# Gated cross-attention followed by a mixture-of-experts feed-forward with top-4 routing

A Trainium2 kernel in raw Bass, and a series of changes to it. Each change is traced through the code, then its result is given.

The kernel handles 8 groups of 512 token rows; each engine has its own instruction stream, and counting semaphores order every shared access. The attention of group g + 1 is interleaved, by the `SLOT` table, with the 18 experts of group g. Attention products rotate through three PSUM banks guarded by `bank_full` and `bank_free`, and each product runs as three float32r passes over high and low halves. Before the loop, expert weights are staged through `gel` and `x_out`, split by the scalar engine and Pool; in the loop `x_out` carries a group's rows from `body_head` to the store in `body_tail`. Pool raises some semaphores at the start, so that the first waits on them find a count.

## The inputs

The reference program's inputs, by name, type and shape:

~~~text
x: float32 [16, 256, 256]
ctx_1024: float32 [16, 77, 256]
fside_Bx16xSxS2_0: float32 [16, 16, 256, 77]
fside_SxS2_0: float32 [256, 77]
mask_BxS2_bf0: bool [16, 77]
g_xattn: float32 [1]
g_ffn: float32 [1]
L0_xattn_Wq: float32 [256, 256]
L0_xattn_bq: float32 [256]
L0_xattn_Wk: float32 [256, 256]
L0_xattn_bk: float32 [256]
L0_xattn_Wv: float32 [256, 256]
L0_xattn_bv: float32 [256]
L0_xattn_Wo: float32 [256, 256]
L0_xattn_bo: float32 [256]
L0_ffn_shared_up: float32 [2, 128, 256]
L0_ffn_shared_down: float32 [2, 256, 128]
L0_ffn_routed_up: float32 [16, 128, 256]
L0_ffn_routed_down: float32 [16, 256, 128]
L0_ffn_router_w: float32 [16, 256]
~~~

## The kernel

This version passes the check below. Parts that the changes do not touch are left out, as marked.

~~~python
from contextlib import ExitStack
import concourse.bass as bass
from concourse import mybir
F32 = mybir.dt.float32
FR = mybir.dt.float32r
U8 = mybir.dt.uint8
U32 = mybir.dt.uint32
ALU = mybir.AluOpType
ACT = mybir.ActivationFunctionType
X = mybir.AxisListType.X
B, T, E = 16, 256, 256
H, D, S = 16, 16, 77
N_SHARED, N_ROUTED, TOP_K, HID = 2, 16, 4, 128
NE = N_SHARED + N_ROUTED
LN_EPS = 1e-5
SCALE = D ** -0.5
P = 128
TOK = 512
G = B * T // TOK
TILES = TOK // P
BPG = TOK // T
C = E // P
HPC = H // C
QH = 4
QN = H // QH
QW = QH * S
HS = H * S
NCH = -(-HS // P)
HSP = NCH * P
SPLIT = -(-HPC * S // P)
FIRST2 = HPC * S // P
NSLOT = SPLIT + NCH - FIRST2
HB = 3
LAG = 2
CTX = B * S
HI, LO = 0, 1
PASSES = ((HI, HI), (HI, LO), (LO, HI))
NBANK = 3
def att_units():
    u = [("XT", 0), ("XT", 1), ("Q", 0), ("Q", 1)]
    for step in ("S0", "S1", "PT0", "S2", "PT1", "PV0", "S3", "PT2", "PT3", "PV1"):
        k = {"S": QN, "P": 3}[step[0]] if step[:2] != "PV" else 1
        u += [(step, i) for i in range(k)]
    return u + [("O", 0), ("O", 1), ("X2", 0), ("X2", 1), ("R", 0), ("RT", 0), ("GT", 0)]
UNITS = att_units()
BANK = {u: i % NBANK for i, u in enumerate(UNITS)}
USE = {u: i // NBANK for i, u in enumerate(UNITS)}
USES = [sum(1 for u in UNITS if BANK[u] == k) for k in range(NBANK)]
KW = [412, 410, 410]
K_UNITS = [(m, sum(KW[:i]), KW[i]) for m in range(C) for i in range(len(KW))]
V_UNITS = B // 2
CTX_UNITS = len(K_UNITS) + V_UNITS
CTX_USES = [len(range(k, CTX_UNITS, NBANK)) for k in range(NBANK)]
def full_count(u, n):
    return n * USES[BANK[u]] + (CTX_USES[BANK[u]] + USE[u] + 1)
V_PIECES = []
# ... lines 57 to 64 left out
SLOT = {"LN1": 0, "XT": 1, "Q": 2, "S0": 3, "S1": 4, "N0": 4, "N1": 5, "PT0": 6, "S2": 6, "PT1": 7, "N2": 7,
        "PV0": 8, "S3": 8, "PT2": 9, "N3": 9, "PT3": 11, "PV1": 12, "O": 13, "LN2": 13, "X2": 15, "R": 15,
        "RT": 16, "GATE": 16, "GT": 17}
WP = NE // 2
ROUTER_STEPS = 18
def block_program(nc, x, ctxT, mask, attn_mask, g_x, g_f, wkvT, wqoT, bqk, bo, bv, wffn, wr, ident_c, pick_c, iota_c,
                  out):
    with ExitStack() as es:
        def sb(name, shape, dt=F32):
            return es.enter_context(nc.sbuf_tensor(name, shape, dt))
        def sem(name):
            return es.enter_context(nc.semaphore(name))
        k_scr = nc.dram_tensor("k_scr", [2, C, P, CTX], F32, kind="Internal").ap()
        v_scr = nc.dram_tensor("v_scr", [B, S, 2, E], F32, kind="Internal").ap()
        x1_scr = nc.dram_tensor("x1_scr", [G, P, TILES * E], F32, kind="Internal").ap()
        w_ffn = sb("w_ffn", [P, 2, NE, 4 * P], FR)
        w_qo = sb("w_qo", [P, 2, 2, C * E], FR)
        w_rt = sb("w_rt", [P, 2, C * N_ROUTED], FR)
        pick = sb("pick", [P, N_ROUTED, P], FR)
        k_blk = sb("k_blk", [P, 2, C, HPC * S], FR)
        v_blk = sb("v_blk", [P, 2, NSLOT, P], FR)
# ... lines 86 to 97 left out
        ident = sb("ident", [P, P])
        pick_f = sb("pick_f", [P, N_ROUTED])
        iota = sb("iota", [P, N_ROUTED])
        am = sb("am", [P, 2, S])
        mask_u = sb("mask_u", [P, BPG * S], U8)
# ... lines 103 to 106 left out
        bv_b = sb("bv_b", [P, E])
        wr_f = sb("wr_f", [P, C * N_ROUTED])
        g_raw = sb("g_raw", [P, 2])
        g_tan = sb("g_tan", [P, 2])
# ... lines 111 to 121 left out
        r_rcp = sb("r_rcp", [P, TILES])
        r_exp = sb("r_exp", [P, TILES, N_ROUTED])
        r_prob = sb("r_prob", [P, TILES, N_ROUTED])
        r_top = sb("r_top", [P, TILES, 8])
        r_idx = sb("r_idx", [P, TILES, 8], U32)
        r_idf = sb("r_idf", [P, TILES, 8])
        r_eq = sb("r_eq", [P, TILES, N_ROUTED, TOP_K])
        r_sel = sb("r_sel", [P, TILES, N_ROUTED])
        gate2 = sb("gate2", [P, TILES, 2 * N_ROUTED])
        ctx_raw = scr[:, :, 0:CTX]
        ctx_t = [p_t[:, l, :, :].rearrange("p k n -> p (k n)")[:, 0:C * CTX].rearrange("p (c n) -> p c n", c=C)
# ... lines 133 to 137 left out
        kv_raw = x_res
        qo_raw = x_out
        lg_t = scr[0:N_ROUTED, 1, 0:TOK]
        ffn_t = scr[:, 0, 0:C * TOK].rearrange("p (c n) -> p c n", c=C)
        w_stage = [gel[:, :, :].rearrange("p a n -> p (a n)"), x_out[:, :, :].rearrange("p a n -> p (a n)")]
        banks = [es.enter_context(nc.psum_tensor(f"bank{k}", [P, 512], F32)) for k in range(NBANK)]
        up_ps = [es.enter_context(nc.psum_tensor(f"up_ps{k}", [P, 512], F32)) for k in range(2)]
        dn_ps = [es.enter_context(nc.psum_tensor(f"dn_ps{k}", [P, 512], F32)) for k in range(C)]
        gt_ps = es.enter_context(nc.psum_tensor("gt_ps", [P, 512], F32))
        bank_full = [sem(f"bank_full{k}") for k in range(NBANK)]
        bank_free = [sem(f"bank_free{k}") for k in range(NBANK)]
        consts_in, ctx_in, kv_in, qo_in, small_in = (sem(s) for s in (
            "consts_in", "ctx_in", "kv_in", "qo_in", "small_in"))
        ctx_hi, ctx_lo, kv_hi, kv_lo, qo_hi, qo_lo = (sem(s) for s in (
            "ctx_hi", "ctx_lo", "kv_hi", "kv_lo", "qo_hi", "qo_lo"))
        k_hi, v_hi, v_lo = (sem(s) for s in ("k_hi", "v_hi", "v_lo"))
        k_stored = [sem("k_stored0"), sem("k_stored1")]
        v_stored = [sem("v_stored0"), sem("v_stored1")]
        w_in = [sem("w_in0"), sem("w_in1")]
        w_hi, w_lo, zeroed, picked, tan_done, tbo_done = (sem(s) for s in (
            "w_hi", "w_lo", "zeroed", "picked", "tan_done", "tbo_done"))
        x_loaded, mask_loaded, mask_neg, mask_ready = (sem(s) for s in (
            "x_loaded", "mask_loaded", "mask_neg", "mask_ready"))
        ln_stats, ln_aggr, ln_var, ln_rstd, xn_ready, xr_ready = (sem(s) for s in (
            "ln_stats", "ln_aggr", "ln_var", "ln_rstd", "xn_ready", "xr_ready"))
        xt_hi, q_hi, pt_hi, ot_hi = (sem(s) for s in ("xt_hi", "q_hi", "pt_hi", "ot_hi"))
        kblk_loaded, vblk_loaded = sem("kblk_loaded"), sem("vblk_loaded")
        max_done, shifted, exp_done, sum_done, rden_done, p_ready = (sem(s) for s in (
            "max_done", "shifted", "exp_done", "sum_done", "rden_done", "p_ready"))
        router, r_exped = sem("router"), sem("r_exped")
        x2_hi, x2_lo = sem("x2_hi"), sem("x2_lo")
        up_full, up_read, gate_full, gated, h_hi, h_lo, down_done = (sem(s) for s in (
            "up_full", "up_read", "gate_full", "gated", "h_hi", "h_lo", "down_done"))
        ffn_read, fout_full, fout_added = sem("ffn_read"), sem("fout_full"), sem("fout_added")
        xo_loaded, x1_stored, out_stored = sem("xo_loaded"), sem("x1_stored"), sem("out_stored")
        x_v = x.rearrange("(g t p) e -> g p t e", t=TILES, p=P)
        out_v = out.rearrange("(g t p) e -> g p t e", t=TILES, p=P)
        x1_v = x1_scr.rearrange("g p (t e) -> g p t e", t=TILES)
        mask_v = mask.rearrange("(g b) s -> g (b s)", b=BPG)
        def f32(ap):
            return ap.bitcast(F32)
        def bc_mid(ap, k):
            return ap.unsqueeze(1).to_broadcast([ap.shape[0], k, ap.shape[1]])
        def bc_last(ap, k):
            return ap.unsqueeze(2).to_broadcast([ap.shape[0], ap.shape[1], k])
        def bank(u):
            return banks[BANK[u]]
        block = es.enter_context(nc.Block())
        @block.sync
        def _(sp):
            def load_blocks_k(b, filled_by, count):
                if filled_by is not None:
                    sp.wait_ge(zeroed, 5)
                    sp.wait_ge(bank_full[BANK[filled_by]], count)
                for h8 in range(HPC):
                    sp.dma_start(f32(k_blk[D * h8:D * h8 + D, :, :, S * h8:S * h8 + S]).rearrange("p l c s -> p (l c) s"),
                                 k_scr[:, :, D * h8:D * h8 + D, bass.ds(b * S, S)].rearrange("l c p s -> p (l c) s"))\
                        .then_inc(kblk_loaded, 16)
            def load_blocks_v(b, filled_by, count):
                if filled_by is not None:
                    sp.wait_ge(zeroed, 5)
                    sp.wait_ge(bank_full[BANK[filled_by]], count)
                v_b = v_scr[bass.ds(b, 1)].rearrange("o s l e -> (o s) l e")
                for h, s0, n, slot, p0 in V_PIECES:
                    c0 = D * (h % HPC)
                    sp.dma_start(f32(v_blk[p0:p0 + n, :, slot, c0:c0 + D]),
                                 v_b[s0:s0 + n, :, D * h:D * h + D]).then_inc(vblk_loaded, 16)
# ... lines 205 to 223 left out
            for i in range(V_UNITS):
                sp.wait_ge(v_lo, i + 1)
                for j in range(2):
                    sp.dma_start(v_scr[2 * i + j], f32(v_st[0:S, :, i % 2, j * E:(j + 1) * E])).then_inc(v_stored[i % 2], 16)
            def load_w(p):
                if p == 1:
                    sp.wait_ge(qo_lo, 1)
                if p >= 2:
                    sp.wait_ge(w_lo, p - 1)
                sp.dma_start(w_stage[p % 2], wffn[:, p * 2 * 512:(p + 1) * 2 * 512]).then_inc(w_in[p % 2], 16)
            load_w(0)
            load_w(1)
            for k in range(2):
                sp.wait_ge(k_stored[k], 16 * (len(K_UNITS) // 2))
            for k in range(2):
                sp.wait_ge(v_stored[k], 32 * (V_UNITS // 2))
            sp.wait_ge(zeroed, 5)
            load_blocks_k(0, None, 0)
            load_blocks_v(0, None, 0)
            for p in range(2, WP):
                load_w(p)
            load_blocks_k(1, ("S1", QN - 1), full_count(("S1", QN - 1), 0))
            load_blocks_v(1, ("PV0", 0), full_count(("PV0", 0), 0))
            sp.wait_ge(bank_free[BANK[("O", 1)]], full_count(("O", 1), 0))
            sp.dma_start(x1_v[0], x_res[:, :, :]).then_inc(x1_stored, 16)
            def body_head(g, n):
                sp.wait_ge(x1_stored, 16 * g + 16)
                sp.wait_ge(zeroed, 5)
                sp.wait_ge(out_stored, 16 * g + 16)
                sp.dma_start(x_out[:, :, :], x1_v[bass.ds(g, 1)].rearrange("o p t e -> (o p) t e"))\
                    .then_inc(xo_loaded, 16)
            def body_tail(g):
                sp.wait_ge(zeroed, 5)
                sp.wait_ge(fout_added, 2 * g + 4)
                sp.dma_start(out_v[bass.ds(g, 1)].rearrange("o p t e -> (o p) t e"), x_out[:, :, :])\
                    .then_inc(out_stored, 16)
            with sp.Fori(0, G - 1) as g:
                n = g + 1
                sp.wait_ge(xr_ready, n)
                sp.wait_ge(zeroed, 5)
                sp.wait_ge(xn_ready, 8 * n - 4)
                sp.dma_start(x_in[:, :, :], x_v[bass.ds(n, 1)].rearrange("o p t e -> (o p) t e"))\
                    .then_inc(x_loaded, 16)
                sp.wait_ge(zeroed, 5)
# ... lines 268 to 272 left out
                load_blocks_k(2 * n, u, full_count(u, g))
                u = ("PV1", 0)
                load_blocks_v(2 * n, u, full_count(u, g))
                u = ("S1", QN - 1)
                load_blocks_k(2 * n + 1, u, full_count(u, n))
                u = ("PV0", 0)
                load_blocks_v(2 * n + 1, u, full_count(u, n))
                u = ("O", 1)
                sp.wait_ge(zeroed, 5)
                sp.wait_ge(bank_free[BANK[u]], full_count(u, n))
                sp.dma_start(x1_v[bass.ds(n, 1)].rearrange("o p t e -> (o p) t e"), x_res[:, :, :])\
                    .then_inc(x1_stored, 16)
                body_tail(g)
            body_head(G - 1, G)
            body_tail(G - 1)
            sp.wait_ge(out_stored, 16 * G + 16)
            sp.wait_ge(x1_stored, 16 * G)
        @block.scalar
        def _(act):
            act.wait_ge(ctx_in, 16)
            for c in range(C):
                nc.scalar.activation(ctx_t[HI][:, c, :], ctx_raw[:, c, :], ACT.Copy).then_inc(ctx_hi, 1)
            act.wait_ge(kv_in, 16)
            nc.scalar.activation(w_kv[:, HI, :, :].rearrange("p a n -> p (a n)"),
                                 kv_raw[:, :, :].rearrange("p a n -> p (a n)"), ACT.Copy).then_inc(kv_hi, 1)
            act.wait_ge(qo_in, 16)
            nc.scalar.activation(w_qo[:, HI, :, :].rearrange("p a n -> p (a n)"),
                                 qo_raw[:, :, :].rearrange("p a n -> p (a n)"), ACT.Copy).then_inc(qo_hi, 1)
            act.wait_ge(small_in, 7 * 16)
            nc.scalar.activation(w_rt[:, HI, :], wr_f[:, :], ACT.Copy).then_inc(qo_hi, 1)
            nc.scalar.activation(g_tan[:, :], g_raw[:, :], ACT.Tanh).then_inc(tan_done, 1)
            for i, (m, off, w) in enumerate(K_UNITS):
                act.wait_ge(bank_full[i % NBANK], i // NBANK + 1)
                if i >= 2:
                    act.wait_ge(k_stored[i % 2], 16 * (i // 2))
                nc.scalar.activation(k_st[:, HI, i % 2, 0:w], banks[i % NBANK][:, 0:w], ACT.Identity,
                                     bias=b_qk[:, C + m:C + m + 1]).then_inc(k_hi, 1)
            for i in range(V_UNITS):
                k = len(K_UNITS) + i
                act.wait_ge(bank_free[k % NBANK], k // NBANK + 1)
                if i >= 2:
                    act.wait_ge(v_stored[i % 2], 32 * (i // 2))
                nc.scalar.activation(v_st[0:S, HI, i % 2, :],
                                     v_f[0:S, 2 * (i % 2):2 * (i % 2) + 2, :].rearrange("p a n -> p (a n)"),
                                     ACT.Copy).then_inc(v_hi, 1)
            def split_w(p):
                act.wait_ge(w_in[p % 2], 16 * (p // 2 + 1))
                nc.scalar.activation(w_ffn[:, HI, 2 * p:2 * p + 2, :].rearrange("p a n -> p (a n)"), w_stage[p % 2],
                                     ACT.Copy).then_inc(w_hi, 1)
            def take_xt(step, n, k):
                for c in range(C):
                    act.wait_ge(bank_full[BANK[(step, c)]], full_count((step, c), n))
                    nc.scalar.activation(xo_t[:, HI, c, :], bank((step, c))[:, :], ACT.Copy).then_inc(xt_hi, 1)
            def take_q(n):
                for m in range(C):
                    act.wait_ge(bank_full[BANK[("Q", m)]], full_count(("Q", m), n))
                    nc.scalar.activation(q_t[:, HI, m, :], bank(("Q", m))[:, :], ACT.Identity,
                                         bias=b_qk[:, m:m + 1]).then_inc(q_hi, 1)
            def exps(t, n):
                act.wait_ge(shifted, 4 * n + t + 1)
                nc.scalar.activation(scr[:, t % 2, 0:HS], scr[:, t % 2, 0:HS], ACT.Exp).then_inc(exp_done, 1)
            def take_pt(t, n):
                for i in range(3):
                    u = (f"PT{t}", i)
                    k = min(4, NCH - 4 * i)
                    act.wait_ge(bank_full[BANK[u]], full_count(u, n))
                    nc.scalar.activation(p_t[:, HI, 4 * i:4 * i + k, P * (t % 2):P * (t % 2) + P],
                                         bank(u)[:, 0:k * P].rearrange("p (k n) -> p k n", k=k),
                                         ACT.Copy).then_inc(pt_hi, 1)
            def take_o(j, n):
                u = (f"PV{j}", 0)
                act.wait_ge(bank_full[BANK[u]], full_count(u, n))
                nc.scalar.activation(xo_t[:, HI, :, T * j:T * j + T], bank(u)[:, :].rearrange("p (c n) -> p c n", c=C),
                                     ACT.Copy).then_inc(ot_hi, 1)
            def take_logits(n):
                act.wait_ge(bank_full[BANK[("R", 0)]], full_count(("R", 0), n))
                nc.scalar.activation(lg_t, bank(("R", 0))[0:N_ROUTED, :], ACT.Copy)\
                    .then_inc(bank_free[BANK[("R", 0)]], 1)
            def router_exp(n):
                act.wait_ge(bank_free[BANK[("RT", 0)]], full_count(("RT", 0), n))
                nc.scalar.activation(r_exp[:, :, :], r_exp[:, :, :], ACT.Exp).then_inc(r_exped, 1)
            def take_gates(n):
                act.wait_ge(bank_full[BANK[("GT", 0)]], full_count(("GT", 0), n))
                nc.scalar.activation(gate_t[0:2 * N_ROUTED, :], bank(("GT", 0))[0:2 * N_ROUTED, :], ACT.Copy)\
                    .then_inc(bank_free[BANK[("GT", 0)]], 1)
            def attention(e, n):
# ... lines 359 to 373 left out
                if e == SLOT["GATE"]:
                    router_exp(n)
                if e == SLOT["GT"]:
                    take_gates(n)
            def hand_over(n):
                act.wait_ge(xt_hi, 4 * n + 4)
                nc.scalar.activation(x2_t[:, HI, :, :], f32(xo_t[:, HI, :, :]), ACT.Copy).then_inc(x2_hi, 1)
            def gelu(e, g):
                act.wait_ge(up_full, NE * g + e + 1)
                act.wait_ge(h_lo, NE * g + e + 1)
                nc.scalar.activation(gel[:, e % 2, :], up_ps[e % 2][:, :], ACT.Gelu).then_inc(up_read, 1)
            def hidden_hi(e, g):
                if e < N_SHARED:
                    act.wait_ge(up_read, NE * g + e + 3)
                else:
                    act.wait_ge(gated, N_ROUTED * g + e - N_SHARED + 2)
                act.wait_ge(down_done, NE * g + e + 1)
                nc.scalar.activation(hid[:, e % HB, HI, :], gel[:, e % 2, :], ACT.Copy).then_inc(h_hi, 1)
            def take_ffn(g):
                act.wait_ge(down_done, NE * g + NE + HB)
                for m in range(C):
                    nc.scalar.activation(ffn_t[:, m, :], dn_ps[m][:, :], ACT.Copy, scale=g_tan[:, 1:2])\
                        .then_inc(ffn_read, 1)
            for k in range(2):
                act.wait_ge(k_stored[k], 16 * (len(K_UNITS) // 2))
            for e in range(NE):
                attention(e, 0)
                if e < WP:
                    split_w(e)
            for k in range(2):
                act.wait_ge(v_stored[k], 32 * (V_UNITS // 2))
            hand_over(0)
            with act.Fori(0, G - 1) as g:
                for e in range(NE):
                    gelu(e, g)
                    attention(e, g + 1)
                    hidden_hi(e, g)
                act.wait_ge(up_full, NE * g + NE)
                hand_over(g + 1)
                take_ffn(g)
# ... lines 414 to 418 left out
        def _(dve):
# ... lines 420 to 441 left out
            for i, (m, off, w) in enumerate(K_UNITS):
                dve.wait_ge(k_hi, i + 1)
                nc.vector.scalar_tensor_tensor(out=k_st[:, LO, i % 2, 0:w], in0=banks[i % NBANK][:, 0:w],
                                               scalar=b_qk[:, C + m:C + m + 1], in1=f32(k_st[:, HI, i % 2, 0:w]),
                                               op0=ALU.add, op1=ALU.subtract).then_inc(bank_free[i % NBANK], 1)
            def v_split(i):
                dve.wait_ge(v_hi, i + 1)
                nc.vector.tensor_tensor(v_st[0:S, LO, i % 2, :],
                                        v_f[0:S, 2 * (i % 2):2 * (i % 2) + 2, :].rearrange("p a n -> p (a n)"),
                                        f32(v_st[0:S, HI, i % 2, :]), ALU.subtract).then_inc(v_lo, 1)
            for i in range(V_UNITS):
                k = len(K_UNITS) + i
# ... lines 454 to 460 left out
            def additive_mask(n):
                dve.wait_ge(mask_loaded, 16 * n + 16)
                nc.vector.tensor_scalar(mask_f[:, :, :].rearrange("p b s -> p (b s)"), mask_u[:, :], -3e38, 3e38,
                                        ALU.mult, ALU.mult).then_inc(mask_neg, 1)
                dve.wait_ge(mask_neg, n + 1)
                for t in range(2):
                    nc.vector.tensor_tensor(am_b[:, :, t, :], mask_f[:, :, :], bc_mid(am[:, t, :], BPG), ALU.add)\
                        .then_inc(mask_ready, 1)
            def carry_wait():
                nc.vector.memset(unused[:, :], 0.0)
            def layer_norm(src, n, k):
# ... lines 472 to 480 left out
                for t in range(TILES):
                    nc.vector.tensor_scalar(xn[:, t, :], src[:, t, :], mv[:, t, 0:1], rstd[:, t:t + 1],
                                            ALU.subtract, ALU.mult).then_inc(xn_ready, 1)
            def take_xt(step, n, k):
                for c in range(C):
                    dve.wait_ge(xt_hi, 4 * n + 2 * k + c + 1)
                    nc.vector.tensor_tensor(xo_t[:, LO, c, :], bank((step, c))[:, :], f32(xo_t[:, HI, c, :]),
                                            ALU.subtract).then_inc(bank_free[BANK[(step, c)]], 1)
            def take_q(n):
                for m in range(C):
                    dve.wait_ge(q_hi, 2 * n + m + 1)
                    nc.vector.scalar_tensor_tensor(out=q_t[:, LO, m, :], in0=bank(("Q", m))[:, :],
                                                   scalar=b_qk[:, m:m + 1], in1=f32(q_t[:, HI, m, :]),
                                                   op0=ALU.add, op1=ALU.subtract)\
                        .then_inc(bank_free[BANK[("Q", m)]], 1)
# ... lines 496 to 511 left out
            def normal(t, n):
                s = scr[:, t % 2, 0:HS].rearrange("p (h s) -> p h s", h=H)
                dve.wait_ge(exp_done, 4 * n + t + 1)
                nc.vector.tensor_reduce(den[:, t % 2, :], s, X, ALU.add).then_inc(sum_done, 1)
                dve.wait_ge(sum_done, 4 * n + t + 1)
                nc.vector.reciprocal(rden[:, t % 2, :], den[:, t % 2, :]).then_inc(rden_done, 1)
            def take_pt(t, n):
                for i in range(3):
                    u = (f"PT{t}", i)
                    k = min(4, NCH - 4 * i)
                    dve.wait_ge(pt_hi, 12 * n + 3 * t + i + 1)
                    nc.vector.tensor_tensor(p_t[:, LO, 4 * i:4 * i + k, P * (t % 2):P * (t % 2) + P],
                                            bank(u)[:, 0:k * P].rearrange("p (k n) -> p k n", k=k),
                                            f32(p_t[:, HI, 4 * i:4 * i + k, P * (t % 2):P * (t % 2) + P]),
                                            ALU.subtract).then_inc(bank_free[BANK[u]], 1)
            def take_o(j, n):
                u = (f"PV{j}", 0)
                dve.wait_ge(ot_hi, 2 * n + j + 1)
                nc.vector.tensor_tensor(xo_t[:, LO, :, T * j:T * j + T],
                                        bank(u)[:, :].rearrange("p (c n) -> p c n", c=C),
                                        f32(xo_t[:, HI, :, T * j:T * j + T]), ALU.subtract)\
                    .then_inc(bank_free[BANK[u]], 1)
            def residual(n):
                dve.wait_ge(xr_ready, n + 1)
                for i in range(2):
                    u = ("O", i)
                    dve.wait_ge(bank_full[BANK[u]], full_count(u, n))
                    nc.vector.scalar_tensor_tensor(out=x_res[:, 2 * i:2 * i + 2, :],
                                                   in0=bank(u)[:, :].rearrange("p (t n) -> p t n", t=2),
                                                   scalar=g_tan[:, 0:1], in1=x_res[:, 2 * i:2 * i + 2, :],
                                                   op0=ALU.mult, op1=ALU.add).then_inc(bank_free[BANK[u]], 1)
                for i in range(2):
                    dve.wait_ge(bank_free[BANK[("O", i)]], full_count(("O", i), n))
            def gates(n):
# ... lines 546 to 580 left out
                dve.wait_ge(router, base + 16)
                nc.vector.tensor_copy(gate2[:, :, 0:N_ROUTED].bitcast(FR), r_prob[:, :, :]).then_inc(router, 1)
                dve.wait_ge(router, base + 17)
                nc.vector.tensor_tensor(gate2[:, :, N_ROUTED:2 * N_ROUTED], r_prob[:, :, :],
                                        gate2[:, :, 0:N_ROUTED], ALU.subtract).then_inc(router, 1)
            def attention(e, n):
                if e == SLOT["LN1"]:
# ... lines 588 to 611 left out
            def hand_over(n):
                for c in range(C):
                    dve.wait_ge(bank_free[BANK[("X2", c)]], full_count(("X2", c), n))
                nc.vector.tensor_copy(x2_t[:, LO, :, :], f32(xo_t[:, LO, :, :])).then_inc(x2_lo, 1)
            def gate(e, g):
                if e >= N_SHARED:
                    dve.wait_ge(up_read, NE * g + e + 3)
                    dve.wait_ge(gate_full, N_ROUTED * g + e - N_SHARED + 1)
                    nc.vector.tensor_tensor(gel[:, e % 2, :], gel[:, e % 2, :], gt_ps[:, :], ALU.mult)\
                        .then_inc(gated, 1)
            def add_ffn(g):
                dve.wait_ge(xo_loaded, 16 * g + 16)
                for i in range(2):
                    dve.wait_ge(fout_full, 2 * g + i + 1)
                    nc.vector.tensor_tensor(x_out[:, 2 * i:2 * i + 2, :], x_out[:, 2 * i:2 * i + 2, :],
                                            dn_ps[i][:, :].rearrange("p (t n) -> p t n", t=2), ALU.add)\
                        .then_inc(fout_added, 1)
# ... lines 629 to 634 left out
                for e in range(NE):
                    gate(e, g)
                    attention(e, g + 1)
                dve.wait_ge(up_full, NE * g + NE)
                hand_over(g + 1)
                add_ffn(g)
            for e in range(NE):
                gate(e, G - 1)
            add_ffn(G - 1)
        @block.gpsimd
        def _(pool):
            pool.sem_inc(up_read, 2)
            pool.sem_inc(h_lo, 2)
            pool.sem_inc(down_done, HB)
            pool.sem_inc(fout_added, 2)
            pool.sem_inc(gated, 1)
            pool.sem_inc(out_stored, 16)
            def split_w(p):
                pool.wait_ge(w_hi, p + 1)
                nc.gpsimd.tensor_tensor(w_ffn[:, LO, 2 * p:2 * p + 2, :].rearrange("p a n -> p (a n)"), w_stage[p % 2],
                                        f32(w_ffn[:, HI, 2 * p:2 * p + 2, :]).rearrange("p a n -> p (a n)"),
                                        ALU.subtract).then_inc(w_lo, 1)
            def root(n, k):
                pool.wait_ge(ln_var, 2 * n + k + 1)
                nc.gpsimd.tensor_tensor(rstd[:, :], ve[:, :], neg_half[:, :], ALU.pow).then_inc(ln_rstd, 1)
            def rows(n):
                pool.wait_ge(x_loaded, 16 * n + 16)
                if not isinstance(n, int):
                    pool.wait_ge(x1_stored, 16 * n)
                    pool.wait_ge(xn_ready, 8 * n)
                nc.gpsimd.tensor_tensor(x_res[:, :, :], x_in[:, :, :], bc_mid(bo_b[:, :], TILES), ALU.add)\
                    .then_inc(xr_ready, 1)
            def probabilities(t, n):
                s = scr[:, t % 2, 0:HS].rearrange("p (h s) -> p h s", h=H)
                pool.wait_ge(rden_done, 4 * n + t + 1)
                nc.gpsimd.tensor_tensor(s, s, bc_last(rden[:, t % 2, :], S), ALU.mult).then_inc(p_ready, 1)
            def attention(e, n):
                if e == SLOT["LN1"]:
                    root(n, 0)
                    rows(n)
                for t in range(TILES):
                    if e == SLOT[f"N{t}"]:
                        probabilities(t, n)
                if e == SLOT["LN2"]:
                    root(n, 1)
            def hidden_lo(e, g):
                pool.wait_ge(h_hi, NE * g + e + 1)
                nc.gpsimd.tensor_tensor(hid[:, e % HB, LO, :], gel[:, e % 2, :], f32(hid[:, e % HB, HI, :]),
                                        ALU.subtract).then_inc(h_lo, 1)
            pool.wait_ge(zeroed, 1)
            pool.wait_ge(tbo_done, 1)
            pool.wait_ge(kv_lo, 1)
            for e in range(NE):
                attention(e, 0)
                if e < WP:
                    split_w(e)
            with pool.Fori(0, G - 1) as g:
                for e in range(NE):
                    attention(e, g + 1)
                    hidden_lo(e, g)
            for e in range(NE):
                hidden_lo(e, G - 1)
        @block.tensor
        def _(pe):
            def product(dst, pairs, first=True, last=True):
                k = 0
                for lhs, rhs in pairs:
                    for a, b in PASSES:
                        mm = nc.tensor.matmul(dst, lhs(a), rhs(b), start=first and k == 0,
                                              stop=last and k == 3 * len(pairs) - 1)
                        k += 1
                return mm
            def w_half(w, which, c, m0, m1):
                return lambda l: w[:, l, which, c * E + m0:c * E + m1]
            kv = w_kv[:, :, :, :]
            pe.wait_ge(ctx_lo, 2)
            pe.wait_ge(kv_lo, 1)
            for i, (m, off, w) in enumerate(K_UNITS):
                if i >= NBANK:
                    pe.wait_ge(bank_free[i % NBANK], i // NBANK)
                product(banks[i % NBANK][:, 0:w],
                        [(w_half(kv, 0, c, m * P, m * P + P),
                          lambda l, c=c: ctx_t[l][:, c, off:off + w]) for c in range(C)])\
                    .then_inc(bank_full[i % NBANK], 1)
            for i in range(V_UNITS):
                k = len(K_UNITS) + i
                pe.wait_ge(bank_free[k % NBANK], k // NBANK)
                for j in range(2):
                    b = 2 * i + j
# ... lines 724 to 727 left out
            def refill(u, n):
                pe.wait_ge(bank_free[BANK[u]], full_count(u, n) - 1)
            def read(u, n):
                pe.wait_ge(bank_free[BANK[u]], full_count(u, n))
            def transpose_rows(step, n, k):
                pe.wait_ge(xn_ready, 8 * n + 4 * k + 4)
                for c in range(C):
                    u = (step, c)
                    refill(u, n)
                    for t in range(TILES):
                        mm = nc.tensor.transpose(bank(u)[:, t * P:(t + 1) * P], xn[:, t, c * P:(c + 1) * P],
                                                 ident[:, :])
                    mm.then_inc(bank_full[BANK[u]], 1)
            def queries(n):
                read(("XT", 0), n)
                read(("XT", 1), n)
                for m in range(C):
                    u = ("Q", m)
                    refill(u, n)
                    product(bank(u)[:, :], [(w_half(w_qo, 0, c, m * P, m * P + P),
                                             lambda l, c=c: xo_t[:, l, c, :]) for c in range(C)])\
                        .then_inc(bank_full[BANK[u]], 1)
            def scores(t, n):
                pe.wait_ge(kblk_loaded, (2 * n + t // 2 + 1) * (HPC * 16))
                if t == 0:
                    read(("Q", 0), n)
# ... lines 754 to 761 left out
            def transpose_p(t, n):
                pe.wait_ge(p_ready, 4 * n + t + 1)
                for i in range(3):
                    u = (f"PT{t}", i)
                    refill(u, n)
                    for k in range(4 * i, min(4 * i + 4, NCH)):
                        mm = nc.tensor.transpose(bank(u)[:, (k - 4 * i) * P:(k - 4 * i + 1) * P],
                                                 scr[:, t % 2, k * P:(k + 1) * P], ident[:, :])
                    mm.then_inc(bank_full[BANK[u]], 1)
            def head_outputs(j, n):
                u = (f"PV{j}", 0)
                pe.wait_ge(vblk_loaded, (2 * n + j + 1) * (len(V_PIECES) * 16))
                for i in range(3):
                    read((f"PT{2 * j + 1}", i), n)
                refill(u, n)
                product(bank(u)[:, 0:T], [(lambda l, k=k: v_blk[:, l, k, :], lambda l, k=k: p_t[:, l, k, :])
                                          for k in range(SPLIT)])
                product(bank(u)[:, T:2 * T], [(lambda l, k=k: v_blk[:, l, SPLIT + k - FIRST2, :],
                                               lambda l, k=k: p_t[:, l, k, :]) for k in range(FIRST2, NCH)])\
                    .then_inc(bank_full[BANK[u]], 1)
# ... lines 782 to 792 left out
            def logits(n):
                read(("X2", 0), n)
                read(("X2", 1), n)
                u = ("R", 0)
                refill(u, n)
                product(bank(u)[0:N_ROUTED, :],
                        [(lambda l, c=c: w_rt[:, l, c * N_ROUTED:(c + 1) * N_ROUTED],
                          lambda l, c=c: xo_t[:, l, c, :]) for c in range(C)]).then_inc(bank_full[BANK[u]], 1)
            def logits_rows(n):
                u = ("RT", 0)
                read(("R", 0), n)
                refill(u, n)
                for t in range(TILES):
                    mm = nc.tensor.transpose(bank(u)[:, t * P:(t + 1) * P], scr[:, 1, t * P:(t + 1) * P], ident[:, :])
                mm.then_inc(bank_full[BANK[u]], 1)
            def gate_columns(n):
                u = ("GT", 0)
                pe.wait_ge(router, ROUTER_STEPS * n + ROUTER_STEPS)
                refill(u, n)
                for t in range(TILES):
                    mm = nc.tensor.transpose(bank(u)[0:2 * N_ROUTED, t * P:(t + 1) * P], gate2[:, t, :], ident[:, :])
                mm.then_inc(bank_full[BANK[u]], 1)
            def attention(e, n):
# ... lines 816 to 834 left out
                    logits_rows(n)
                if e == SLOT["GT"]:
                    gate_columns(n)
            def up(e, g):
                if e == 0:
                    pe.wait_ge(x2_hi, g + 1)
                    pe.wait_ge(x2_lo, g + 1)
                pe.wait_ge(up_read, NE * g + e + 1)
                product(up_ps[e % 2][:, :], [(lambda l, c=c: w_ffn[:, l, e, c * P:(c + 1) * P],
                                              lambda l, c=c: x2_t[:, l, c, :]) for c in range(C)])\
                    .then_inc(up_full, 1)
            def spread_gate(e, g):
                r = e - N_SHARED
                if r == 0:
                    pe.wait_ge(bank_free[BANK[("GT", 0)]], full_count(("GT", 0), g))
                pe.wait_ge(gated, N_ROUTED * g + r + 1)
                nc.tensor.matmul(gt_ps[:, :], pick[:, r, :], gate_t[:, :], start=True, stop=True)\
                    .then_inc(gate_full, 1)
            def down(e, g):
                if e == 0:
                    pe.wait_ge(fout_added, 2 * g + 2)
                pe.wait_ge(h_lo, NE * g + e + 3)
                for m in range(C):
                    mm = product(dn_ps[m][:, :], [(lambda l: w_ffn[:, l, e, 2 * P + m * P:2 * P + (m + 1) * P],
                                                   lambda l: hid[:, e % HB, l, :])],
                                 first=e == 0, last=e == NE - 1)
                mm.then_inc(down_done, 1)
            def ffn_rows(g):
                pe.wait_ge(ffn_read, 2 * g + 2)
                for i in range(2):
                    for t in (2 * i, 2 * i + 1):
                        for m in range(C):
                            mm = nc.tensor.transpose(dn_ps[i][:, (t % 2) * E + m * P:(t % 2) * E + (m + 1) * P],
                                                     ffn_t[:, m, t * P:(t + 1) * P], ident[:, :])
                    mm.then_inc(fout_full, 1)
            for e in range(NE):
                attention(e, 0)
            pe.wait_ge(w_lo, WP)
            pe.wait_ge(picked, 1)
            with pe.Fori(0, G - 1) as g:
                for e in range(NE):
                    up(e, g)
                    if e >= N_SHARED:
                        spread_gate(e, g)
                    attention(e, g + 1)
# ... lines 880 to 884 left out
            for e in range(NE):
                up(e, G - 1)
                if e >= N_SHARED:
                    spread_gate(e, G - 1)
                if e >= LAG:
# ... lines 890 to 893 left out
def kernel(x, ctx_1024, fside_Bx16xSxS2_0, fside_SxS2_0, mask_BxS2_bf0, g_xattn, g_ffn, L0_xattn_Wq, L0_xattn_bq,
           L0_xattn_Wk, L0_xattn_bk, L0_xattn_Wv, L0_xattn_bv, L0_xattn_Wo, L0_xattn_bo, L0_ffn_shared_up,
           L0_ffn_shared_down, L0_ffn_routed_up, L0_ffn_routed_down, L0_ffn_router_w):
    import numpy as np
    import concourse.bacc as bacc
    from concourse.bass_utils import run_bass_kernel_spmd
    def by_half(w):
        w = np.asarray(w)
        return w.T.reshape(C, P, w.shape[0]).transpose(1, 0, 2).reshape(P, C * w.shape[0])
    def column(b):
        return np.asarray(b).reshape(C, P).T
    ups = np.concatenate([np.asarray(L0_ffn_shared_up), np.asarray(L0_ffn_routed_up)])
    downs = np.concatenate([np.asarray(L0_ffn_shared_down), np.asarray(L0_ffn_routed_down)])
    up_t = ups.reshape(NE, HID, C, P).transpose(3, 0, 2, 1)
    down_t = downs.transpose(2, 0, 1).reshape(HID, NE, C, P)
    arrays = {
        "x": np.asarray(x).reshape(B * T, E),
        "ctxT": np.asarray(ctx_1024).reshape(CTX, E).T.reshape(C, P, CTX).transpose(1, 0, 2),
        "mask": np.asarray(mask_BxS2_bf0),
        "attn_mask": np.asarray(fside_SxS2_0),
        "g_x": np.asarray(g_xattn).reshape(1, 1),
        "g_f": np.asarray(g_ffn).reshape(1, 1),
        "wkvT": np.concatenate([by_half(L0_xattn_Wk), by_half(L0_xattn_Wv)], axis=1),
        "wqoT": np.concatenate([by_half(L0_xattn_Wq), by_half(L0_xattn_Wo)], axis=1),
        "bqk": np.concatenate([column(L0_xattn_bq), column(L0_xattn_bk)], axis=1),
        "bo": np.asarray(L0_xattn_bo).reshape(1, E),
        "bv": np.asarray(L0_xattn_bv).reshape(1, E),
        "wffn": np.concatenate([up_t.reshape(P, NE, C * P), down_t.reshape(P, NE, C * P)], axis=2).reshape(P, -1),
        "wr": by_half(L0_ffn_router_w),
        "ident": np.eye(P, dtype=np.float32),
        "pick": np.concatenate([np.eye(N_ROUTED), np.eye(N_ROUTED), np.zeros((P - 2 * N_ROUTED, N_ROUTED))])
        .astype(np.float32),
        "iota": np.tile(np.arange(N_ROUTED, dtype=np.float32), (P, 1)),
    }
    arrays = {f"in_{k}": np.ascontiguousarray(v) for k, v in arrays.items()}
    nc = bacc.Bacc("TRN2", target_bir_lowering=False, num_devices=1)
    args = [nc.dram_tensor(k, v.shape, mybir.dt.from_np(v.dtype), kind="ExternalInput").ap()
            for k, v in arrays.items()]
    out = nc.dram_tensor("out_rows", (B * T, E), F32, kind="ExternalOutput").ap()
# ... lines 933 to 936 left out
~~~

## The check

Each version is built for the chip and then run in the instruction-level simulator with its race detector on. The run must end, and the outputs must be finite and agree with the reference within bounds. A version can fail by a data race (a PSUM bank conflict among them), a semaphore race, a deadlock, NaN or inf, wrong values, a read of memory that it has not written, or a refusal by the build. The simulator fills memory that was never written with NaN and refuses most reads of bytes that still belong to an earlier tile.

## Change 1, to the kernel above

~~~diff
--- before.py
+++ after.py
@@ -249,7 +249,7 @@
             def body_head(g, n):
                 sp.wait_ge(x1_stored, 16 * g + 16)
                 sp.wait_ge(zeroed, 5)
-                sp.wait_ge(out_stored, 16 * g + 16)
+                sp.wait_ge(out_stored, 16 * g)
                 sp.dma_start(x_out[:, :, :], x1_v[bass.ds(g, 1)].rearrange("o p t e -> (o p) t e"))\
                     .then_inc(xo_loaded, 16)
             def body_tail(g):
@@ -285,7 +285,7 @@
                 body_tail(g)
             body_head(G - 1, G)
             body_tail(G - 1)
-            sp.wait_ge(out_stored, 16 * G + 16)
+            sp.wait_ge(out_stored, 16 * G)
             sp.wait_ge(x1_stored, 16 * G)
         @block.scalar
         def _(act):
~~~

The counts of `out_stored` awaited in `body_head` and at the end of the sync program each drop by 16, while `pool.sem_inc(out_stored, 16)` stays. Two things are to be checked: whether the last wait on `out_stored` covers the final store to `out`, and whether the load into `x_out` in `body_head` starts only after the previous group's store has finished reading `x_out`.

`pool.sem_inc(out_stored, 16)` puts 16 on the semaphore, and every store in `body_tail` adds 16. G is 8: seven trips of `Fori(0, G - 1)` and the closing `body_tail(G - 1)` make 8 stores, so the count ends at 16 + 128 = 144. The final wait asks for `16 * G` = 128, which is Pool's 16 and seven stores. The wait after it is on `x1_stored`, which the stores of `x_res` raise. Nothing awaits the eighth store, so SP can end with the last 512 rows of `out` still in flight and their increments unordered.

In `body_head` the count `16 * g` includes Pool's 16, so for g of 1 or more it vouches for stores 0 to g - 2 only. Store g - 1 and the new load share SP's queue, and both split the 128 partitions of `x_out` over 16 engines alike. The Trainium skill, page "DMA: Bandwidth & Descriptors", says that when a later descriptor of one queue of one engine completes, an earlier one has finished reading. The rows are read before they are replaced; the end of the program is what breaks.

Verdict: it fails with a semaphore race.

Result: the version failed with a semaphore race.

~~~text
SemaphoreRace: The program ends on core 0 but no engine of the core is ordered after these semaphore increments. Wait for each on core 0 before the program ends (a plain Pool drain also waits for Pool's own DMAs):
  semaphore $170 out_stored: SP (I-611) (incremented it to 144)
~~~

## Change 2, to the kernel above

~~~diff
--- before.py
+++ after.py
@@ -249,7 +249,7 @@
             def body_head(g, n):
                 sp.wait_ge(x1_stored, 16 * g + 16)
                 sp.wait_ge(zeroed, 5)
-                sp.wait_ge(out_stored, 16 * g + 16)
+                sp.wait_ge(out_stored, 16 * g)
                 sp.dma_start(x_out[:, :, :], x1_v[bass.ds(g, 1)].rearrange("o p t e -> (o p) t e"))\
                     .then_inc(xo_loaded, 16)
             def body_tail(g):
@@ -285,7 +285,7 @@
                 body_tail(g)
             body_head(G - 1, G)
             body_tail(G - 1)
-            sp.wait_ge(out_stored, 16 * G + 16)
+            sp.wait_ge(out_stored, 16 * G)
             sp.wait_ge(x1_stored, 16 * G)
         @block.scalar
         def _(act):
@@ -386,7 +386,7 @@
                 if e < N_SHARED:
                     act.wait_ge(up_read, NE * g + e + 3)
                 else:
-                    act.wait_ge(gated, N_ROUTED * g + e - N_SHARED + 2)
+                    act.wait_ge(gated, N_ROUTED * g + e - N_SHARED + 1)
                 act.wait_ge(down_done, NE * g + e + 1)
                 nc.scalar.activation(hid[:, e % HB, HI, :], gel[:, e % 2, :], ACT.Copy).then_inc(h_hi, 1)
             def take_ffn(g):
@@ -647,8 +647,6 @@
             pool.sem_inc(h_lo, 2)
             pool.sem_inc(down_done, HB)
             pool.sem_inc(fout_added, 2)
-            pool.sem_inc(gated, 1)
-            pool.sem_inc(out_stored, 16)
             def split_w(p):
                 pool.wait_ge(w_hi, p + 1)
                 nc.gpsimd.tensor_tensor(w_ffn[:, LO, 2 * p:2 * p + 2, :].rearrange("p a n -> p (a n)"), w_stage[p % 2],
@@ -659,9 +657,8 @@
                 nc.gpsimd.tensor_tensor(rstd[:, :], ve[:, :], neg_half[:, :], ALU.pow).then_inc(ln_rstd, 1)
             def rows(n):
                 pool.wait_ge(x_loaded, 16 * n + 16)
-                if not isinstance(n, int):
-                    pool.wait_ge(x1_stored, 16 * n)
-                    pool.wait_ge(xn_ready, 8 * n)
+                pool.wait_ge(x1_stored, 16 * n)
+                pool.wait_ge(xn_ready, 8 * n)
                 nc.gpsimd.tensor_tensor(x_res[:, :, :], x_in[:, :, :], bc_mid(bo_b[:, :], TILES), ALU.add)\
                     .then_inc(xr_ready, 1)
             def probabilities(t, n):
@@ -847,7 +844,7 @@
                 r = e - N_SHARED
                 if r == 0:
                     pe.wait_ge(bank_free[BANK[("GT", 0)]], full_count(("GT", 0), g))
-                pe.wait_ge(gated, N_ROUTED * g + r + 1)
+                pe.wait_ge(gated, N_ROUTED * g + r)
                 nc.tensor.matmul(gt_ps[:, :], pick[:, r, :], gate_t[:, :], start=True, stop=True)\
                     .then_inc(gate_full, 1)
             def down(e, g):
@@ -909,7 +906,7 @@
     arrays = {
         "x": np.asarray(x).reshape(B * T, E),
         "ctxT": np.asarray(ctx_1024).reshape(CTX, E).T.reshape(C, P, CTX).transpose(1, 0, 2),
-        "mask": np.asarray(mask_BxS2_bf0),
+        "mask": np.asarray(mask_BxS2_bf0).view(np.uint8),
         "attn_mask": np.asarray(fside_SxS2_0),
         "g_x": np.asarray(g_xattn).reshape(1, 1),
         "g_f": np.asarray(g_ffn).reshape(1, 1),
~~~

The initial increments of `gated` and `out_stored` are removed with their waits lowered to match, `rows` waits unconditionally, and the mask is passed as a uint8 view. Two things are to be checked: whether `hidden_hi` and `spread_gate` each still wait for the multiply in `gate` that they depend on, and whether `body_head` still holds its load until the earlier store of `x_out` is complete.

`gate` adds 1 to `gated` for each routed expert, 16 per group, and the count now starts at 0. With r = e - N_SHARED, the multiply of expert r brings it to 16g + r + 1. `hidden_hi` waits for `N_ROUTED * g + e - N_SHARED + 1`, the same number, so it copies `gel` after that multiply. `spread_gate` waits for `N_ROUTED * g + r`, which multiply r - 1 reaches after reading `gt_ps`. At g = 0, r = 0 this is 0 and there is no earlier reader. Since `gate` r waits on `gate_full` for the matmul of the same r and on `up_read` for the `gelu` of the same expert, and on nothing later, no circle forms.

Before `body_head(g)` loads `x_out`, stores 0 to g - 1 have been issued, each worth 16 on `out_stored`. The count `16 * g` is their whole sum, so all of them have landed. The final `16 * G` = 128 equals the 8 stores.

In `rows(0)` the two added waits ask for `16 * 0` and `8 * 0`, which hold at once; a uint8 view of the mask moves no byte. Every lowered wait still names the event that it needs.

Verdict: it passes the check.

Result: the version passed the check.

## Change 3, to the kernel above

~~~diff
--- before.py
+++ after.py
@@ -249,7 +249,7 @@
             def body_head(g, n):
                 sp.wait_ge(x1_stored, 16 * g + 16)
                 sp.wait_ge(zeroed, 5)
-                sp.wait_ge(out_stored, 16 * g + 16)
+                sp.wait_ge(out_stored, 16 * g)
                 sp.dma_start(x_out[:, :, :], x1_v[bass.ds(g, 1)].rearrange("o p t e -> (o p) t e"))\
                     .then_inc(xo_loaded, 16)
             def body_tail(g):
@@ -659,9 +659,8 @@
                 nc.gpsimd.tensor_tensor(rstd[:, :], ve[:, :], neg_half[:, :], ALU.pow).then_inc(ln_rstd, 1)
             def rows(n):
                 pool.wait_ge(x_loaded, 16 * n + 16)
-                if not isinstance(n, int):
-                    pool.wait_ge(x1_stored, 16 * n)
-                    pool.wait_ge(xn_ready, 8 * n)
+                pool.wait_ge(x1_stored, 16 * n)
+                pool.wait_ge(xn_ready, 8 * n)
                 nc.gpsimd.tensor_tensor(x_res[:, :, :], x_in[:, :, :], bc_mid(bo_b[:, :], TILES), ALU.add)\
                     .then_inc(xr_ready, 1)
             def probabilities(t, n):
~~~

The wait on `out_stored` in `body_head` drops by 16, and `rows` now waits on `x1_stored` and `xn_ready` for every `n`, the first included. Two things are to be checked: whether the load into `x_out` still follows the end of the previous group's store, given `pool.sem_inc(out_stored, 16)`, and whether the two waits in `rows(0)` can be met when they are reached.

`pool.sem_inc(out_stored, 16)` stays, so the count `16 * g` is reached with Pool's 16 and g - 1 stores; for g of 1 or more it leaves out store g - 1. That store reads `x_out` and the load writes it, both issued by SP on one queue. Each has 128 partitions as its slowest dimension on both sides, so each uses 16 engines, and a given partition falls to the same engine in both. The Trainium skill, page "DMA: Bandwidth & Descriptors", states that within one queue of one engine descriptors start in order, and that when a later one completes an earlier one has finished reading. The store's read of a row therefore leads the load's write of it. The final wait is still `16 * G + 16` = 144, which is Pool's 16 and 8 stores.

For the first group, `rows(0)` asks for `16 * 0` of `x1_stored` and `8 * 0` of `xn_ready`. Both are 0 and are met on arrival. For a loop value of `n` these waits were there already, so Pool's order is unchanged and nothing is held up.

Verdict: it passes the check.

Result: the version passed the check.

## Change 4, on top of change 3

~~~diff
--- before.py
+++ after.py
@@ -244,12 +244,14 @@
                 load_w(p)
             load_blocks_k(1, ("S1", QN - 1), full_count(("S1", QN - 1), 0))
             load_blocks_v(1, ("PV0", 0), full_count(("PV0", 0), 0))
+            for p in range(5, WP):
+                load_w(p)
             sp.wait_ge(bank_free[BANK[("O", 1)]], full_count(("O", 1), 0))
             sp.dma_start(x1_v[0], x_res[:, :, :]).then_inc(x1_stored, 16)
             def body_head(g, n):
                 sp.wait_ge(x1_stored, 16 * g + 16)
                 sp.wait_ge(zeroed, 5)
-                sp.wait_ge(out_stored, 16 * g)
+                sp.wait_ge(out_stored, 16 * g + 16)
                 sp.dma_start(x_out[:, :, :], x1_v[bass.ds(g, 1)].rearrange("o p t e -> (o p) t e"))\
                     .then_inc(xo_loaded, 16)
             def body_tail(g):
@@ -386,7 +388,7 @@
                 if e < N_SHARED:
                     act.wait_ge(up_read, NE * g + e + 3)
                 else:
-                    act.wait_ge(gated, N_ROUTED * g + e - N_SHARED + 2)
+                    act.wait_ge(gated, N_ROUTED * g + e - N_SHARED + 1)
                 act.wait_ge(down_done, NE * g + e + 1)
                 nc.scalar.activation(hid[:, e % HB, HI, :], gel[:, e % 2, :], ACT.Copy).then_inc(h_hi, 1)
             def take_ffn(g):
~~~

A second loop of `load_w` over `range(5, WP)` is added, the `out_stored` wait in `body_head` rises by 16, and the `gated` wait in `hidden_hi` drops by one. Two things are to be checked: whether the added loads write `w_stage` only when no other access to `gel` or `x_out` is pending, and whether `hidden_hi` reads `gel` only after `gate` has multiplied it.

`w_stage[1]` is `x_out`, and the loop over `range(2, WP)` still stands, so pieces 5 to 8 are loaded twice. The second `load_w(5)` writes `x_out` after `sp.wait_ge(w_lo, 4)`, long since met. The highest `w_lo` that SP has awaited is 7, from the first `load_w(8)`, which covers Pool's `split_w(6)`. Pool's `split_w(7)`, which reads `x_out` and raises `w_lo` to 8, is not covered. The wait for `("PV0", 0)` does not help: it rests on `PT1`, slot 7, which the scalar engine copies before its `split_w(7)`. The load can overwrite piece 7 while Pool reads it, a data race.

`gated` still starts at 1, so `N_ROUTED * g + e - N_SHARED + 1` is reached one multiply early and `hidden_hi` can read `gel` before its own `gate`. This second fault is met later. `gelu(2, 0)` waits for `h_lo` 3, which needs `hidden_lo(0, 0)`. That follows `rows(1)`, which waits on `x1_stored` 16, a store SP issues after the added loads.

Verdict: it fails with a data race.

Result: the version failed with a data race.

~~~text
RaceCondition: Single-core race (core 0)
WRITE(x_out) without proper synchronization with prior op READ(x_out) which is Pool instruction #18, but this WRITE is only synchronized with Pool instructions through #16. The current op is SDMA packets on HWDGE queue of SP (qSPDynamicHW) engines 0,1,2,3,4,5,6,7,8,9,10,11,12,13,14,15 (#112 on engine 0).
Prior Instruction I-1980 :  PL TensorTensor wait:S[w_hi]>=8 out=[dt.float32r@w_ffn_set+16384:[[18432, 128], [1, 1024]]] in=[dt.float32@x_out_set:[[1024, 128], [1, 1024]], dt.float32@w_ffn_set+7168:[[18432, 128], [1, 1024]]] op=AluOpType.subtract  update:S[w_lo]++1
[cut]
~~~

## Change 5, on top of change 3

~~~diff
--- before.py
+++ after.py
@@ -249,7 +249,7 @@
             def body_head(g, n):
                 sp.wait_ge(x1_stored, 16 * g + 16)
                 sp.wait_ge(zeroed, 5)
-                sp.wait_ge(out_stored, 16 * g)
+                sp.wait_ge(out_stored, 16 * g + 16)
                 sp.dma_start(x_out[:, :, :], x1_v[bass.ds(g, 1)].rearrange("o p t e -> (o p) t e"))\
                     .then_inc(xo_loaded, 16)
             def body_tail(g):
~~~

The count of `out_stored` that `body_head` awaits before loading `x_out` is raised from `16 * g` to `16 * g + 16`. Two things are to be checked: whether the raised count can be reached for every `g`, the first included, from `pool.sem_inc(out_stored, 16)` and earlier stores, and whether it means that the previous store has finished reading `x_out`.

`pool.sem_inc(out_stored, 16)` runs at the head of the gpsimd program, before any wait there. For g = 0, `body_head` asks for 16, exactly this amount, and no store is needed. For a later g, SP has already issued the stores of groups 0 to g - 1, each in a `body_tail` that comes earlier in its program. They add 16 * g, which gives `16 * g + 16`. For `body_head(G - 1, G)` that is 16 + 7 * 16 = 128. Each store waits only on `zeroed` and on `fout_added`, not on the load that follows it, so the count can always be reached.

At that moment 16 * g + 16 is also the total of all increments issued so far. The wait therefore cannot pass while any engine's share of store g - 1 is missing, and a landed store has read its rows of `x_out`. The load then writes a tile with no reader left.

The end of the sync program still asks for `16 * G + 16` = 144, Pool's 16 and 8 stores, so the last store is covered as well.

Verdict: it passes the check.

Result: the version passed the check.
